# A change to a kernel

A Trainium2 kernel in Tile for eight cores. Each change is traced through the code before it is run; then its result is given, and at the end why.

## The kernel

This version passes the check below.

~~~python
from contextlib import ExitStack
from types import SimpleNamespace
import concourse.bass as bass
import concourse.tile as tile
from concourse import libnrt, masks, mybir
DT = mybir.dt
ALU = mybir.AluOpType
ACT = mybir.ActivationFunctionType
AX = mybir.AxisListType
N_CORES = 8
ALL = ("core_a", "core_b", "hbm")
def input_shard_spec():
    return {
        "x": (None, ALL, None),
        "ctx_2048": (None, ALL, None),
        "L0_xattn_ssm_kernel": (ALL, None),
        "L0_xattn_D": (ALL,),
        "L0_ffn_w1": (ALL, None),
        "L0_ffn_w2": (None, ALL),
    }
def kernel(tc: tile.TileContext, ins: dict, outs: list) -> None:
    nc = tc.nc
    x, ctx = ins["x"], ins["ctx_2048"]
    ker, dvec = ins["L0_xattn_ssm_kernel"], ins["L0_xattn_D"]
    w1, b1, w2, b2 = ins["L0_ffn_w1"], ins["L0_ffn_b1"], ins["L0_ffn_w2"], ins["L0_ffn_b2"]
    out = outs[0]
    bf, fp, hf = DT.bfloat16, DT.float32, DT.float16
    P, L, HID = 128, 512, 2048
    MAGIC = 1536.0
    TINY = 1e-28
    with (
        tc.sbuf_pool(name="const", bufs=1) as cp,
        tc.sbuf_pool(name="work", bufs=2) as wp,
        tc.tile_pool(name="dram", bufs=1, space=bass.MemoryType.DRAM) as dp,
        tc.psum_pool(name="ps_t", bufs=2) as ps_t,
        tc.psum_pool(name="ps_mm", bufs=2) as ps_mm,
        tc.psum_pool(name="ps_x", bufs=2) as ps_x,
        ExitStack() as head,
        ExitStack() as coll,
    ):
        head.enter_context(tc.manual_schedule())
        C = SimpleNamespace()
        A, B = 1, 0
        w1T = cp.tile([P, 8, 4, 256], bf, name="w1T")
        w2T = cp.tile([P, 8, 2, 512], bf, name="w2T")
        wst = cp.tile([P, 8, 2], fp, name="wst")
        gat = cp.tile([P, 2, 8, L], bf, name="gat")
        ctxn = cp.tile([P, 2, L], bf, name="ctxn")
        xn = cp.tile([P, 2, L], bf, name="xn")
        zk = cp.tile([1, 128], bf, name="zk")
        kpd = dp.tile([1, 256], bf, name="kpd")
        T = [cp.tile([P, 2, L], bf, name=f"T{t}") for t in range(2)]
        dB = cp.tile([P, 4], bf, name="dB")
        w1n = cp.tile([P, 2, L], bf, name="w1n")
        w2n = cp.tile([P, 4, 256], bf, name="w2n")
        b1r = cp.tile([P, HID], bf, name="b1r")
        b2r = cp.tile([P, L], bf, name="b2r")
        idb = cp.tile([P, P], bf, name="idb")
        idh = cp.tile([P, P], hf, name="idh")
        anti = cp.tile([P, P], bf, name="anti")
        ones = cp.tile([P, P], fp, name="ones")
        half = cp.tile([P, 1], fp, name="half")
        warm = cp.tile([P, 1], fp, name="warm")
        zz = cp.tile([P, L], bf, name="zz")
        iv2 = [cp.tile([P, P], bf, name=f"iv2{t}") for t in range(2)]
        kap = ker[:, :]
        def rows(src, t):
            return src[:, 16 * t : 16 * t + 16, :].rearrange("b c l -> c b l")
        nc.vector.memset(idb[:], 0.0)
        nc.vector.memset(half[:], -0.5)
        nc.vector.memset(zz[:], 0.0)
        nc.vector.memset(zk[:], 0.0)
        nc.sync.dma_start(out=ctxn[:, A, :], in_=rows(ctx, A))
        nc.scalar.dma_start(
            out=T[A][:], in_=bass.AP(kap.tensor, kap.offset + 2 * L - 127, [[1, P], [L, 2], [1, L]])
        )
        nc.sync.dma_start(out=dB[:], in_=dvec[:].partition_broadcast(P))
        nc.sync.dma_start(out=w1n[:], in_=w1[:, :].rearrange("(i p) d -> p i d", p=P))
        nc.scalar.activation(warm[:], half[:], ACT.Gelu)
        nc.gpsimd.affine_select(
            out=idb[:], in_=idb[:], compare_op=ALU.not_equal, fill=1.0, base=0,
            pattern=[[-1, P]], channel_multiplier=1,
        )
        nc.gpsimd.dma_start(out=xn[:, A, :], in_=rows(x, A))
        nc.gpsimd.dma_start(out=kpd[:, 128:256], in_=ker[0:1, 0:128])
        gf = gat[:].rearrange("p t r l -> p (t r l)").bitcast(fp)
        nc.gpsimd.memset(gf[:, 0:1536], 0.0)
        nc.scalar.copy(gf[:, 1536:3072], half[:].to_broadcast([P, 1536]))
        nc.sync.dma_start(out=w2n[:], in_=w2[:, :].rearrange("(i p) d -> p i d", p=P))
        nc.sync.dma_start(out=kpd[:, 0:128], in_=zk[:])
        nc.sync.dma_start(out=ctxn[:, B, :], in_=rows(ctx, B))
        nc.sync.dma_start(out=xn[:, B, :], in_=rows(x, B))
        nc.sync.dma_start(
            out=T[B][:, 1, :], in_=bass.AP(kap.tensor, kap.offset + L - 127, [[1, P], [1, L]])
        )
        nc.sync.dma_start(
            out=T[B][:, 0, 128:512], in_=bass.AP(kap.tensor, kap.offset + 1, [[1, P], [1, 384]])
        )
        nc.sync.dma_start(
            out=T[B][:, 0, 0:128], in_=bass.AP(kpd[:].tensor, kpd[:].offset + 1, [[1, P], [1, P]])
        )
        nc.vector.tensor_copy(idh[:], idb[:])
        ia = idb[:]
        nc.vector.tensor_copy(anti[:], bass.AP(ia.tensor, ia.offset + P - 1, [list(ia.ap[0]), [-1, P]]))
        nc.vector.memset(ones[:], 1.0)
        for t in range(2):
            nc.vector.memset(iv2[t][:], 0.0)
        nc.vector.memset(gf[:, 3072:4096], 0.0)
        def warmup(n):
            d = ps_x.tile([P, L], fp, name="dummy", tag="x1")
            for _ in range(n):
                nc.tensor.matmul(d[:], zz[:, 0:P], zz[:], start=True, stop=True)
        myw1 = cp.tile([P, 4, 256], bf, name="myw1")
        myw2 = cp.tile([P, 2, 512], bf, name="myw2")
        myst = cp.tile([P, 2], fp, name="myst")
        mys4 = cp.tile([P, 2, 2], fp, name="mys4")
        wmean = cp.tile([P, 2], fp, name="wmean")
        S = [{}, {}]
        x1s = [None, None]
        if True:
            def ctx_rev(t):
                cr = wp.tile([P, L], bf, name="cr")
                cb = ctxn[:, t, :]
                nc.vector.tensor_copy(cr[:], bass.AP(cb.tensor, cb.offset + L - 1, [list(cb.ap[0]), [-1, L]]))
                S[t]["cr"] = cr
            def ctx_tr(t):
                pk = ps_t.tile([P, 4, P], bf, name="pk", tag="pt")
                for m in range(4):
                    nc.tensor.transpose(pk[:, m, :], S[t]["cr"][:, (3 - m) * P : (4 - m) * P], idb[:])
                kx = wp.tile([P, 2, 4, 96], bf, name="kx")
                pkv = pk[:].rearrange("p m (h c) -> p h m c", h=2)
                nc.vector.tensor_copy(kx[:, :, :, 0:64], pkv)
                nc.scalar.copy(kx[:, :, :, 64:96], pkv[:, :, :, 0:32])
                S[t]["kx"] = kx
                S[t]["kv"] = wp.tile([P, 2, 4, 288], bf, name="kv")
            def kv_mul(t, m):
                kx, kv = S[t]["kx"], S[t]["kv"]
                if m == 4:
                    nc.vector.tensor_mul(kv[:, :, :, 256:288], kx[:, :, :, 0:32], kx[:, :, :, 32:64])
                    return
                kb = kx[:, 0, m, 0:64]
                pd = list(kb.ap[0])
                nc.vector.tensor_mul(
                    kv[:, :, m, 0:256].rearrange("p h (e c) -> p h e c", e=4),
                    bass.AP(kb.tensor, kb.offset, [pd, [384, 2], [0, 4], [1, 64]]),
                    bass.AP(kb.tensor, kb.offset, [pd, [384, 2], [8, 4], [1, 64]]),
                )
            def q_stats(t, st=None):
                mv = wp.tile([P, 2], fp, name="mv")
                rs = wp.tile([P, 1], fp, name="rs")
                if st is None:
                    st = wp.tile([P, 6], fp, name="st")
                    nc.vector.bn_stats(st[:], xn[:, t, :])
                nc.vector.bn_aggr(mv[:], st[:])
                nc.vector.tensor_scalar(rs[:], mv[:, 1:2], 1e-5, None, op0=ALU.add)
                nc.gpsimd.tensor_tensor(rs[:], rs[:], half[:], op=ALU.pow)
                S[t].update(mv=mv, rs=rs)
            def q_norm(t):
                qn = wp.tile([P, L], bf, name="qn")
                nc.vector.tensor_scalar(
                    qn[:], xn[:, t, :], S[t]["mv"][:, 0:1], S[t]["rs"][:], op0=ALU.subtract, op1=ALU.mult
                )
                S[t]["qn"] = qn
            def q_tr(t):
                pq = ps_t.tile([P, 4, P], bf, name="pq", tag="pt")
                for m in range(4):
                    nc.tensor.transpose(pq[:, m, :], S[t]["qn"][:, m * P : m * P + P], idb[:])
                S[t]["pq"] = pq
            def q_ext(t):
                qx = wp.tile([P, 4, 2, 128], bf, name="qx")
                pqv = S[t]["pq"][:].rearrange("p m (h c) -> p m h c", h=2)
                nc.vector.tensor_copy(qx[:, :, :, 0:64], pqv)
                nc.scalar.copy(qx[:, :, :, 64:120], pqv[:, :, :, 0:56])
                S[t]["qx"] = qx
            def t_mask(t):
                tv = T[t][:, :, 0:P]
                nc.gpsimd.affine_select(
                    out=tv, in_=tv, compare_op=ALU.is_ge, fill=0.0, base=-127,
                    pattern=[[0, 2], [1, P]], channel_multiplier=1,
                )
            def t_diag(t, eng):
                if eng is nc.vector:
                    for h in range(2):
                        eng.scalar_tensor_tensor(
                            T[t][:, h, 0:P], anti[:], dB[:, 2 * t + h : 2 * t + h + 1], T[t][:, h, 0:P],
                            op0=ALU.mult, op1=ALU.add,
                        )
                    return
                jd = wp.tile([P, 2, P], bf, name="jd")
                eng.tensor_mul(
                    jd[:],
                    anti[:].unsqueeze(1).to_broadcast([P, 2, P]),
                    dB[:, 2 * t : 2 * t + 2].unsqueeze(2).to_broadcast([P, 2, P]),
                )
                tv = T[t][:, :, 0:P]
                eng.tensor_add(tv, tv, jd[:])
            def conv(t, lb):
                kv = S[t]["kv"]
                y = ps_mm.tile([P, 2, 512], fp, name="y", tag="mm")
                for h in range(2):
                    for m in range(lb + 1):
                        d = lb - m
                        nc.tensor.matmul(
                            y[:, h, 0:288], T[t][:, h, P * d : P * d + P], kv[:, h, m, :],
                            start=(m == 0), stop=(m == lb),
                        )
                Y = wp.tile([P, 2, 5, 88], bf, name="Y", bufs=3)
                ye = y[:, :, 0:256].rearrange("p h (e c) -> p h e c", e=4)
                nc.scalar.copy(Y[:, :, 0:4, 24:88], ye)
                nc.scalar.copy(
                    Y[:, :, 4, 24:88].rearrange("p h (r c) -> p h r c", r=2),
                    y[:, :, 256:288].unsqueeze(2).to_broadcast([P, 2, 2, 32]),
                )
                nc.scalar.copy(Y[:, :, 1:4, 0:24], ye[:, :, 1:4, 40:64])
                S[t]["Y", lb] = Y
            def zmul(t, lb):
                Y, qx = S[t]["Y", lb], S[t]["qx"]
                Z = wp.tile([P, 8, 2, 64], bf, name="Z", bufs=3)
                qb, yb = qx[:, lb, 0, :], Y[:, 0, 0, :]
                qp, yp = list(qb.ap[0]), list(yb.ap[0])
                nc.vector.tensor_mul(
                    Z[:, 0:5, :, :],
                    bass.AP(yb.tensor, yb.offset + 24, [yp, [88, 5], [440, 2], [1, 64]]),
                    bass.AP(qb.tensor, qb.offset, [qp, [8, 5], [128, 2], [1, 64]]),
                )
                nc.vector.tensor_mul(
                    Z[:, 5:8, :, :],
                    bass.AP(yb.tensor, yb.offset + 88 + 16, [yp, [80, 3], [440, 2], [1, 64]]),
                    bass.AP(qb.tensor, qb.offset + 56, [qp, [-8, 3], [128, 2], [1, 64]]),
                )
                S[t]["Z", lb] = Z
            def dsum(t, lb):
                x1, Z = x1s[t], S[t]["Z", lb]
                xs = x1[:, lb * P : lb * P + P]
                for d in range(8):
                    nc.tensor.matmul(xs, Z[:, d, :, :], idb[:], start=(d == 0), stop=False)
                nc.tensor.matmul(xs, idb[:], xn[:, t, lb * P : lb * P + P], start=False, stop=True)
            def f_stats(t, part):
                lo, hi = ((0, 384), (384, 512))[part]
                s, x1 = S[t], x1s[t]
                if part == 0:
                    s["st2"] = wp.tile([P, 2, 6], fp, name="st2")
                    s["ext"] = wp.tile([P, 4], fp, name="ext")
                nc.vector.bn_stats(s["st2"][:, part, :], x1[:, lo:hi])
                nc.vector.tensor_reduce(s["ext"][:, 2 * part : 2 * part + 1], x1[:, lo:hi], axis=AX.X, op=ALU.max)
                if part == 1:
                    mv = wp.tile([P, 2], fp, name="mv2")
                    nc.vector.bn_aggr(mv[:], s["st2"][:])
                    kk = wp.tile([P, 1], fp, name="kk")
                    nc.vector.tensor_scalar(
                        kk[:], mv[:, 1:2], 512 * (1 + 1e-6), 512e-11, op0=ALU.mult, op1=ALU.add
                    )
                    nc.gpsimd.tensor_tensor(kk[:], kk[:], half[:], op=ALU.pow)
                    s.update(mv2=mv, kk=kk)
                nc.vector.tensor_reduce(
                    s["ext"][:, 2 * part + 1 : 2 * part + 2], x1[:, lo:hi], axis=AX.X, op=ALU.min
                )
            def f_scale(t):
                s = S[t]
                mv, kk = s["mv2"], s["kk"]
                nm = wp.tile([P, 1], fp, name="nm")
                nc.vector.tensor_scalar(nm[:], mv[:, 0:1], -1.0, None, op0=ALU.mult)
                dm = wp.tile([P, 4], fp, name="dm")
                nc.vector.tensor_scalar(dm[:], s["ext"][:], mv[:, 0:1], kk[:], op0=ALU.subtract, op1=ALU.mult)
                mc = wp.tile([P, 1], fp, name="mc")
                nc.vector.tensor_reduce(mc[:], dm[:], axis=AX.X, op=ALU.max, apply_absolute_value=True)
                nc.vector.tensor_scalar(mc[:], mc[:], 1e-5, 1.0 / 127, op0=ALU.max, op1=ALU.mult)
                rc = wp.tile([P, 1], fp, name="rc")
                nc.vector.reciprocal(rc[:], mc[:])
                sc = wp.tile([P, 1], fp, name="sc")
                nc.vector.tensor_mul(sc[:], rc[:], kk[:])
                bq = wp.tile([P, 1], fp, name="bq")
                nc.vector.tensor_scalar(bq[:], sc[:], nm[:], MAGIC, op0=ALU.mult, op1=ALU.add)
                s.update(mc=mc, sc=sc, bq=bq)
            def f_quant(t, act):
                s = S[t]
                q16 = wp.tile([P, L], hf, name="q16")
                if act:
                    nc.scalar.activation(q16[:], x1s[t][:], ACT.Identity, bias=s["bq"][:], scale=s["sc"][:])
                else:
                    nc.vector.tensor_scalar(q16[:], x1s[t][:], s["sc"][:], s["bq"][:], op0=ALU.mult, op1=ALU.add)
                s["q16"] = q16
            def f_tr(t):
                s = S[t]
                pq = ps_t.tile([P, 4, P], hf, name="pq2", tag="pt")
                for m in range(4):
                    nc.tensor.transpose(pq[:, m, :], s["q16"][:, m * P : m * P + P], idh[:])
                qT = wp.tile([P, 4, P], bf, name="qT")
                nc.vector.tensor_scalar(qT[:], pq[:], -MAGIC, None, op0=ALU.add)
                s["qT"] = qT
            def f_bias(t):
                s = S[t]
                de = wp.tile([P, 1], fp, name="de")
                nc.vector.tensor_mul(de[:], s["mc"][:], wmean[:, 0:1])
                iv = wp.tile([P, 1], fp, name="iv")
                nc.vector.reciprocal(iv[:], de[:])
                nc.vector.tensor_copy(iv2[t][:, 0:1], iv[:])
                nc.vector.tensor_tensor(iv2[t][:, 1:2], iv[:], iv2[t][:, 0:1], op=ALU.subtract)
                s["de"] = de
            def f_bias_tr(t):
                s = S[t]
                pv = ps_t.tile([P, P], bf, name="pv", tag="pt")
                nc.tensor.transpose(pv[:], iv2[t][:], idb[:])
                ivT = wp.tile([P, P], bf, name="ivT")
                nc.vector.tensor_copy(ivT[:], pv[:])
                s["ivT"] = ivT
            def f_res(t):
                xb = wp.tile([P, L], fp, name="xb")
                xc = wp.tile([P, L], fp, name="xc")
                nc.scalar.copy(xc[:], x1s[t][:])
                nc.gpsimd.tensor_add(xb[:], xc[:], b2r[:])
                S[t]["xb"] = xb
            def mm1(t, n, bias=True):
                s = S[t]
                if n == 0:
                    s["g"] = wp.tile([P, HID], bf, name="g")
                    s["ss4"] = wp.tile([P, 4], fp, name="ss4")
                if n % 2 == 0:
                    s["h"] = ps_mm.tile([P, 2, 512], fp, name="h", tag="mm")
                hh = s["h"][:, n % 2, :]
                for k in range(4):
                    nc.tensor.matmul(
                        hh, s["qT"][:, k, :], w1T[:, 2 * n : 2 * n + 2, k, :], start=(k == 0), stop=False
                    )
                if bias:
                    mm1b(t, n)
            def mm1b(t, n):
                s = S[t]
                hh = s["h"][:, n % 2, :]
                nc.tensor.matmul(hh, s["ivT"][:], b1r[:, n * 512 : n * 512 + 512], start=False, stop=True)
                gs = s["g"][:, n * 512 : n * 512 + 512]
                nc.scalar.activation(gs, hh, ACT.Gelu, scale=s["de"][:])
            def f_sq(t, n):
                s = S[t]
                sq = wp.tile([P, 512], bf, name="sq")
                nc.scalar.activation(
                    sq[:], s["g"][:, n * 512 : n * 512 + 512], ACT.Square, accum_out=s["ss4"][:, n : n + 1]
                )
            def f_max(t, n):
                s = S[t]
                gs = s["g"][:, n * 512 : n * 512 + 512]
                ab = wp.tile([P, 512], DT.uint16, name="ab")
                nc.vector.tensor_scalar(ab[:], gs.bitcast(DT.uint16), 0x7FFF, None, op0=ALU.bitwise_and)
                if n == 0:
                    s["fo"] = ab[:].bitcast(bf)
                else:
                    fo = wp.tile([P, 512], bf, name="fo")
                    nc.vector.tensor_tensor(fo[:], s["fo"], ab[:].bitcast(bf), op=ALU.max)
                    s["fo"] = fo[:]
            def f_max_end(t):
                s = S[t]
                f2 = wp.tile([P, 256], bf, name="f2")
                nc.vector.tensor_tensor(f2[:], s["fo"][:, 0:256], s["fo"][:, 256:512], op=ALU.max)
                am2 = wp.tile([P, 1], fp, name="am2")
                nc.vector.tensor_reduce(am2[:], f2[:], axis=AX.X, op=ALU.max)
                r2 = wp.tile([P, 1], fp, name="r2")
                nc.vector.tensor_scalar(
                    r2[:], am2[:], 1e-5 * (HID * 1e-6) ** 0.5, 1.0 / 127, op0=ALU.max, op1=ALU.mult
                )
                nc.vector.reciprocal(r2[:], r2[:])
                s.update(am2=am2, r2=r2)
                s["h16"] = wp.tile([P, HID], hf, name="h16")
            def f_hq(t, c):
                s = S[t]
                sl = slice(c * 1024, c * 1024 + 1024)
                nc.vector.tensor_scalar(
                    s["h16"][:, sl], s["g"][:, sl], s["r2"][:], MAGIC, op0=ALU.mult, op1=ALU.add
                )
            def f_d2(t):
                s = S[t]
                k2 = wp.tile([P, 1], fp, name="k2")
                nc.vector.tensor_reduce(k2[:], s["ss4"][:], axis=AX.X, op=ALU.add)
                nc.vector.tensor_scalar(k2[:], k2[:], HID * 1e-6, None, op0=ALU.add)
                nc.gpsimd.tensor_tensor(k2[:], k2[:], half[:], op=ALU.pow)
                s["k2"] = k2
            def f_d2b(t):
                s = S[t]
                m2 = wp.tile([P, 1], fp, name="m2")
                nc.vector.tensor_scalar(m2[:], s["am2"][:], s["k2"][:], 1e-5, op0=ALU.mult, op1=ALU.max)
                dd = wp.tile([P, 1], fp, name="dd")
                nc.vector.tensor_scalar(dd[:], m2[:], wmean[:, 1:2], 1.0 / 127, op0=ALU.mult, op1=ALU.mult)
                s["dd"] = dd
            def htrans(t, c):
                s = S[t]
                if c == 0:
                    s["hT"] = wp.tile([P, 16, P], bf, name="hT")
                ph = ps_t.tile([P, 4, P], hf, name="ph", tag="pt")
                for i in range(4):
                    m = 4 * c + i
                    nc.tensor.transpose(ph[:, i, :], s["h16"][:, m * P : m * P + P], idh[:])
                hs = s["hT"][:, 4 * c : 4 * c + 4, :]
                if c % 2 == 0:
                    nc.scalar.activation(hs, ph[:], ACT.Copy, bias=-MAGIC)
                else:
                    nc.vector.tensor_scalar(hs, ph[:], -MAGIC, None, op0=ALU.add)
            def mm2(t, lo, hi, ms):
                s = S[t]
                s["o"] = ps_mm.tile([P, 2, 512], fp, name="o", tag="mm")
                o = s["o"][:, 0, 0 : hi - lo]
                for m in ms:
                    nc.tensor.matmul(
                        o, s["hT"][:, m, :], w2T[:, m // 2, m % 2, lo:hi],
                        start=(m == 0), stop=(m == 15),
                    )
            def finish(t, lo, hi, sem):
                s = S[t]
                ob = wp.tile([P, hi - lo], bf, name="ob", bufs=3, tag="ob")
                nc.vector.scalar_tensor_tensor(
                    ob[:], s["o"][:, 0, 0 : hi - lo], s["dd"][:], s["xb"][:, lo:hi], op0=ALU.mult, op1=ALU.add
                )
                for arm in tc.SwitchCoreId([mybir.EngineType.Pool]):
                    me = arm.logical % 8
                    phys = [
                        libnrt.logical_to_physical_core_id(r, arm.node_id_4, trn_type="TRN2")
                        for r in range(arm.logical - me, arm.logical - me + 8)
                    ]
                    em = [libnrt.get_dma_mask_from_physical(ph, phys[0]) for ph in phys]
                    if me:
                        pa = libnrt.PhysicalAddress.from_phys(phys[0])
                        C.cc.remote_dma(
                            gat[:, t, me, lo:hi], ob[:], remote_sem=sem,
                            pid=pa.pnc, routing_id=arm.pa.rid, dma_engine_mask=em[me],
                        )
                    else:
                        n = sum(bin(mk).count("1") for mk in em[1:])
                        C.cc.wait_inc(sem, n, acquire=[gat[:, t, 1:8, lo:hi]])
                nc.scalar.dma_start(out=out[:, 16 * t : 16 * t + 16, lo:hi].rearrange("b c l -> c b l"), in_=ob[:])
                for r in range(1, 8):
                    c0 = 32 * r + 16 * t
                    eng = nc.gpsimd if r % 2 else nc.sync
                    eng.dma_start(out=out[:, c0 : c0 + 16, lo:hi].rearrange("b c l -> c b l"), in_=gat[:, t, r, lo:hi])
            def wtrans1(j):
                pt = ps_t.tile([P, 2, 256], bf, name="pt", tag="pt")
                for d in range(2):
                    for i in range(2):
                        nc.tensor.transpose(
                            pt[:, d, i * P : i * P + P], w1n[:, i, (2 * j + d) * P : (2 * j + d + 1) * P], idb[:]
                        )
                nc.scalar.activation(myw1[:, 2 * j : 2 * j + 2, :], pt[:], ACT.Sign)
            def send1():
                return C.cc.remote_dma_broadcast_einops(
                    w1T[:], myw1[:], remote_sem=C.sems[0], repeat="R p a b -> S p R a b"
                )
            def wabs(i, c):
                sv = (w1n, w2n)[i][:].rearrange("p a b -> p (a b)")
                asc = wp.tile([P, 512], bf, name="asc")
                nc.scalar.activation(
                    asc[:], sv[:, 512 * c : 512 * c + 512], ACT.Abs, accum_out=mys4[:, i, c : c + 1]
                )
            def wstat():
                pm = ps_t.tile([P, 4], fp, name="pm", tag="pt")
                nc.tensor.matmul(pm[:], ones[:], mys4[:].rearrange("p a b -> p (a b)"), start=True, stop=True)
                nc.vector.tensor_reduce(myst[:], pm[:].rearrange("p (a b) -> p a b", a=2), axis=AX.X, op=ALU.add)
                return C.cc.remote_dma_broadcast_einops(
                    wst[:], myst[:], remote_sem=C.sems[2], repeat="R p a -> S p R a"
                )
            def wmeans():
                nc.gpsimd.tensor_add(wst[:, 0:4, :], wst[:, 0:4, :], wst[:, 4:8, :])
                nc.gpsimd.tensor_add(wst[:, 0:2, :], wst[:, 0:2, :], wst[:, 2:4, :])
                nc.gpsimd.tensor_add(wst[:, 0, :], wst[:, 0, :], wst[:, 1, :])
                nc.gpsimd.tensor_scalar(wmean[:], wst[:, 0, :], 1.0 / (HID * L), TINY, op0=ALU.mult, op1=ALU.max)
            def wtrans2(i):
                pt = ps_t.tile([P, 512], bf, name="pt", tag="pt")
                for o in range(4):
                    nc.tensor.transpose(pt[:, o * P : o * P + P], w2n[:, o, i * P : i * P + P], idb[:])
                nc.scalar.activation(myw2[:, i, :], pt[:], ACT.Sign)
            def send2():
                return C.cc.remote_dma_broadcast_einops(
                    w2T[:], myw2[:], remote_sem=C.sems[1], repeat="R p a b -> S p R a b"
                )
            warmup(5)
            ctx_rev(A)
            ctx_tr(A)
            t_mask(A)
            t_diag(A, nc.gpsimd)
            stA = wp.tile([P, 6], fp, name="st")
            nc.vector.bn_stats(stA[:], xn[:, A, :])
            kv_mul(A, 4)
            q_stats(A, stA)
            warmup(4)
            kv_mul(A, 0)
            kv_mul(A, 1)
            C.cc = coll.enter_context(
                tc.collective(
                    replica_groups=[list(range(N_CORES))],
                    shared_outs=[w1T[:], w2T[:], wst[:], gat[:]],
                    sems=6,
                )
            )
            C.sems = C.cc.sems
            nc.gpsimd.memset(b1r[:].bitcast(fp), 0.0)
            conv(A, 0)
            q_norm(A)
            q_tr(A)
            q_ext(A)
            conv(A, 1)
            kv_mul(A, 2)
            zmul(A, 0)
            ctx_rev(B)
            stB = wp.tile([P, 6], fp, name="st")
            nc.vector.bn_stats(stB[:], xn[:, B, :])
            t_mask(B)
            t_diag(B, nc.gpsimd)
            head.close()
            actreg = ExitStack()
            actreg.enter_context(tc.manual_schedule(engines={mybir.EngineType.Activation, mybir.EngineType.Pool}))
            x1s[A] = ps_x.tile([P, L], fp, name="x1", tag="x1")
            x1s[B] = ps_x.tile([P, L], fp, name="x1", tag="x1")
            wtrans1(0)
            kv_mul(A, 3)
            conv(A, 2)
            wtrans1(1)
            i1 = send1()
            zmul(A, 1)
            dsum(A, 0)
            conv(A, 3)
            q_stats(B, stB)
            ctx_tr(B)
            wabs(0, 0)
            zmul(A, 2)
            dsum(A, 1)
            q_norm(B)
            q_tr(B)
            kv_mul(B, 0)
            kv_mul(B, 4)
            conv(B, 0)
            dsum(A, 2)
            zmul(A, 3)
            kv_mul(B, 1)
            q_ext(B)
            wabs(0, 1)
            conv(B, 1)
            dsum(A, 3)
            kv_mul(B, 2)
            zmul(B, 0)
            wabs(1, 0)
            conv(B, 2)
            kv_mul(B, 3)
            dsum(B, 0)
            zmul(B, 1)
            f_stats(A, 0)
            f_stats(A, 1)
            wabs(1, 1)
            conv(B, 3)
            dsum(B, 1)
            zmul(B, 2)
            f_scale(A)
            i3 = wstat()
            f_quant(A, True)
            dsum(B, 2)
            zmul(B, 3)
            f_tr(A)
            f_stats(B, 0)
            dsum(B, 3)
            f_stats(B, 1)
            C.cc.wait_inc(C.sems[2], i3, acquire=[wst[:]])
            wmeans()
            f_scale(B)
            f_bias(A)
            f_bias_tr(A)
            f_quant(B, True)
            wtrans2(0)
            wtrans2(1)
            nc.gpsimd.dma_start(out=b1r[0:2, :], in_=b1[:].partition_broadcast(2))
            nc.gpsimd.dma_start(out=b2r[:], in_=b2[:].partition_broadcast(P))
            i2 = send2()
            C.cc.wait_inc(C.sems[0], i1, acquire=[w1T[:]])
            C.cc.wait_inc(C.sems[1], i2, acquire=[w2T[:]])
            actreg.close()
            mm1(A, 0, False)
            mm1(A, 1, False)
            mm1b(A, 0)
            mm1b(A, 1)
            f_bias(B)
            f_sq(A, 0)
            f_sq(A, 1)
            f_max(A, 0)
            mm1(A, 2)
            f_sq(A, 2)
            f_tr(B)
            f_bias_tr(B)
            f_max(A, 1)
            mm1(A, 3)
            f_sq(A, 3)
            f_max(A, 2)
            f_max(A, 3)
            mm1(B, 0)
            f_sq(B, 0)
            f_max_end(A)
            f_hq(A, 0)
            f_hq(A, 1)
            mm1(B, 1)
            f_sq(B, 1)
            f_d2(A)
            f_max(B, 0)
            htrans(A, 0)
            htrans(A, 1)
            mm1(B, 2)
            f_sq(B, 2)
            f_max(B, 1)
            f_d2b(A)
            htrans(A, 2)
            htrans(A, 3)
            mm1(B, 3)
            f_sq(B, 3)
            f_max(B, 2)
            f_max(B, 3)
            f_max_end(B)
            f_hq(B, 0)
            f_hq(B, 1)
            f_res(A)
            mm2(A, 0, 512, range(16))
            f_d2(B)
            f_res(B)
            htrans(B, 0)
            htrans(B, 1)
            f_d2b(B)
            htrans(B, 2)
            htrans(B, 3)
            finish(A, 0, 512, C.sems[3])
            mm2(B, 0, 256, range(16))
            finish(B, 0, 256, C.sems[4])
            mm2(B, 256, 512, range(16))
            finish(B, 256, 512, C.sems[5])
            coll.close()
~~~

## The check

Each version is built for the chip and then run in the instruction-level simulator with its race detector on. The run must end, and the outputs must be finite and agree with the reference within bounds. A version can fail by a data race, a semaphore race, a deadlock, NaN or inf, wrong values, a read of memory that it has not written, or a refusal by the build. The simulator fills memory that was never written with NaN and refuses most reads of bytes that still belong to an earlier tile. Tile gives a tile its slot at its first write; tiles of one tag take their slots in the order in which the code first writes them, while other ready work may be reordered; a deadlock over slots is found when the kernel is built. The race detector takes semaphore waits and drains, with what follows from them, as order. Queue order serves between TensorE's matmuls and transposes, except in the row-tile case below; on another engine it does not order a compute instruction's write after an earlier compute instruction's read, whatever the distance. It also counts as data races, when nothing orders them, two engines on one PSUM bank and 32-partition quadrant, reads included; two matmuls from different row tiles of one tiling mode into one bank and quadrant; and two Pool instructions in which different Q7 cores both read or both write the same 16 partitions, the cores being counted from each operand's start partition. A wait on an engine's compute instruction covers its earlier compute instructions. Most reads of SBUF or PSUM bytes last written under another tensor's name are refused, padding included.

## Change 1, to the kernel above

~~~diff
--- before.py
+++ after.py
@@ -27,7 +27,8 @@
     bf, fp, hf = DT.bfloat16, DT.float32, DT.float16
     P, L, HID = 128, 512, 2048
     MAGIC = 1536.0
-    TINY = 1e-28
+    FL = 1e-5 / 127
+    TINY = 1e-28 * FL
     with (
         tc.sbuf_pool(name="const", bufs=1) as cp,
         tc.sbuf_pool(name="work", bufs=2) as wp,
@@ -60,6 +61,9 @@
         anti = cp.tile([P, P], bf, name="anti")
         ones = cp.tile([P, P], fp, name="ones")
         half = cp.tile([P, 1], fp, name="half")
+        plush = cp.tile([P, 1], fp, name="plush")
+        mone = cp.tile([P, 1], fp, name="mone")
+        magic = cp.tile([P, 1], fp, name="magic")
         warm = cp.tile([P, 1], fp, name="warm")
         zz = cp.tile([P, L], bf, name="zz")
         iv2 = [cp.tile([P, P], bf, name=f"iv2{t}") for t in range(2)]
@@ -102,7 +106,10 @@
         nc.vector.tensor_copy(idh[:], idb[:])
         ia = idb[:]
         nc.vector.tensor_copy(anti[:], bass.AP(ia.tensor, ia.offset + P - 1, [list(ia.ap[0]), [-1, P]]))
-        nc.vector.memset(ones[:], 1.0)
+        nc.vector.memset(ones[:], FL / (HID * L))
+        nc.vector.memset(plush[:], 0.5)
+        nc.vector.memset(mone[:], -1.0)
+        nc.vector.memset(magic[:], MAGIC)
         for t in range(2):
             nc.vector.memset(iv2[t][:], 0.0)
         nc.vector.memset(gf[:, 3072:4096], 0.0)
@@ -114,14 +121,14 @@
         myw2 = cp.tile([P, 2, 512], bf, name="myw2")
         myst = cp.tile([P, 2], fp, name="myst")
         mys4 = cp.tile([P, 2, 2], fp, name="mys4")
-        wmean = cp.tile([P, 2], fp, name="wmean")
+        wmean = cp.tile([P, 3], fp, name="wmean")
         S = [{}, {}]
         x1s = [None, None]
         if True:
-            def ctx_rev(t):
+            def ctx_rev(t, eng=nc.vector):
                 cr = wp.tile([P, L], bf, name="cr")
                 cb = ctxn[:, t, :]
-                nc.vector.tensor_copy(cr[:], bass.AP(cb.tensor, cb.offset + L - 1, [list(cb.ap[0]), [-1, L]]))
+                eng.tensor_copy(cr[:], bass.AP(cb.tensor, cb.offset + L - 1, [list(cb.ap[0]), [-1, L]]))
                 S[t]["cr"] = cr
             def ctx_tr(t):
                 pk = ps_t.tile([P, 4, P], bf, name="pk", tag="pt")
@@ -133,14 +140,14 @@
                 nc.scalar.copy(kx[:, :, :, 64:96], pkv[:, :, :, 0:32])
                 S[t]["kx"] = kx
                 S[t]["kv"] = wp.tile([P, 2, 4, 288], bf, name="kv")
-            def kv_mul(t, m):
+            def kv_mul(t, m, eng=nc.vector):
                 kx, kv = S[t]["kx"], S[t]["kv"]
                 if m == 4:
-                    nc.vector.tensor_mul(kv[:, :, :, 256:288], kx[:, :, :, 0:32], kx[:, :, :, 32:64])
+                    eng.tensor_mul(kv[:, :, :, 256:288], kx[:, :, :, 0:32], kx[:, :, :, 32:64])
                     return
                 kb = kx[:, 0, m, 0:64]
                 pd = list(kb.ap[0])
-                nc.vector.tensor_mul(
+                eng.tensor_mul(
                     kv[:, :, m, 0:256].rearrange("p h (e c) -> p h e c", e=4),
                     bass.AP(kb.tensor, kb.offset, [pd, [384, 2], [0, 4], [1, 64]]),
                     bass.AP(kb.tensor, kb.offset, [pd, [384, 2], [8, 4], [1, 64]]),
@@ -235,50 +242,35 @@
                 for d in range(8):
                     nc.tensor.matmul(xs, Z[:, d, :, :], idb[:], start=(d == 0), stop=False)
                 nc.tensor.matmul(xs, idb[:], xn[:, t, lb * P : lb * P + P], start=False, stop=True)
-            def f_stats(t, part):
-                lo, hi = ((0, 384), (384, 512))[part]
+            def f_stats(t):
                 s, x1 = S[t], x1s[t]
-                if part == 0:
-                    s["st2"] = wp.tile([P, 2, 6], fp, name="st2")
-                    s["ext"] = wp.tile([P, 4], fp, name="ext")
-                nc.vector.bn_stats(s["st2"][:, part, :], x1[:, lo:hi])
-                nc.vector.tensor_reduce(s["ext"][:, 2 * part : 2 * part + 1], x1[:, lo:hi], axis=AX.X, op=ALU.max)
-                if part == 1:
-                    mv = wp.tile([P, 2], fp, name="mv2")
-                    nc.vector.bn_aggr(mv[:], s["st2"][:])
-                    kk = wp.tile([P, 1], fp, name="kk")
-                    nc.vector.tensor_scalar(
-                        kk[:], mv[:, 1:2], 512 * (1 + 1e-6), 512e-11, op0=ALU.mult, op1=ALU.add
-                    )
-                    nc.gpsimd.tensor_tensor(kk[:], kk[:], half[:], op=ALU.pow)
-                    s.update(mv2=mv, kk=kk)
-                nc.vector.tensor_reduce(
-                    s["ext"][:, 2 * part + 1 : 2 * part + 2], x1[:, lo:hi], axis=AX.X, op=ALU.min
-                )
+                st = wp.tile([P, 6], fp, name="st2")
+                mv = wp.tile([P, 2], fp, name="mv2")
+                ik = wp.tile([P, 1], fp, name="ik")
+                xc = wp.tile([P, L], fp, name="xc")
+                nc.vector.bn_stats(st[:], x1[:])
+                nc.vector.bn_aggr(mv[:], st[:])
+                nc.vector.tensor_scalar(
+                    ik[:], mv[:, 1:2], FL * FL * 512 * (1 + 1e-6), FL * FL * 512e-11, op0=ALU.mult, op1=ALU.add
+                )
+                nc.scalar.activation(xc[:], x1[:], ACT.Identity, bias=mv[:, 0:1], scale=-1.0)
+                nc.gpsimd.tensor_tensor(ik[:], ik[:], plush[:], op=ALU.pow)
+                s.update(mv2=mv, ik=ik, xc=xc)
             def f_scale(t):
                 s = S[t]
-                mv, kk = s["mv2"], s["kk"]
-                nm = wp.tile([P, 1], fp, name="nm")
-                nc.vector.tensor_scalar(nm[:], mv[:, 0:1], -1.0, None, op0=ALU.mult)
-                dm = wp.tile([P, 4], fp, name="dm")
-                nc.vector.tensor_scalar(dm[:], s["ext"][:], mv[:, 0:1], kk[:], op0=ALU.subtract, op1=ALU.mult)
-                mc = wp.tile([P, 1], fp, name="mc")
-                nc.vector.tensor_reduce(mc[:], dm[:], axis=AX.X, op=ALU.max, apply_absolute_value=True)
-                nc.vector.tensor_scalar(mc[:], mc[:], 1e-5, 1.0 / 127, op0=ALU.max, op1=ALU.mult)
+                am = wp.tile([P, 1], fp, name="am")
+                nc.vector.tensor_reduce(am[:], s["xc"][:], axis=AX.X, op=ALU.max, apply_absolute_value=True)
+                nc.vector.tensor_scalar(am[:], am[:], 1.0 / 127, s["ik"][:], op0=ALU.mult, op1=ALU.max)
                 rc = wp.tile([P, 1], fp, name="rc")
-                nc.vector.reciprocal(rc[:], mc[:])
-                sc = wp.tile([P, 1], fp, name="sc")
-                nc.vector.tensor_mul(sc[:], rc[:], kk[:])
-                bq = wp.tile([P, 1], fp, name="bq")
-                nc.vector.tensor_scalar(bq[:], sc[:], nm[:], MAGIC, op0=ALU.mult, op1=ALU.add)
-                s.update(mc=mc, sc=sc, bq=bq)
+                nc.vector.reciprocal(rc[:], am[:])
+                s["rc"] = rc
             def f_quant(t, act):
                 s = S[t]
                 q16 = wp.tile([P, L], hf, name="q16")
                 if act:
-                    nc.scalar.activation(q16[:], x1s[t][:], ACT.Identity, bias=s["bq"][:], scale=s["sc"][:])
+                    nc.scalar.activation(q16[:], s["xc"][:], ACT.Identity, bias=magic[:], scale=s["rc"][:])
                 else:
-                    nc.vector.tensor_scalar(q16[:], x1s[t][:], s["sc"][:], s["bq"][:], op0=ALU.mult, op1=ALU.add)
+                    nc.vector.tensor_scalar(q16[:], s["xc"][:], s["rc"][:], MAGIC, op0=ALU.mult, op1=ALU.add)
                 s["q16"] = q16
             def f_tr(t):
                 s = S[t]
@@ -286,16 +278,19 @@
                 for m in range(4):
                     nc.tensor.transpose(pq[:, m, :], s["q16"][:, m * P : m * P + P], idh[:])
                 qT = wp.tile([P, 4, P], bf, name="qT")
-                nc.vector.tensor_scalar(qT[:], pq[:], -MAGIC, None, op0=ALU.add)
+                if t == A:
+                    nc.scalar.activation(qT[:], pq[:], ACT.Copy, bias=-MAGIC)
+                else:
+                    nc.vector.tensor_scalar(qT[:], pq[:], -MAGIC, None, op0=ALU.add)
                 s["qT"] = qT
             def f_bias(t):
                 s = S[t]
+                iv = wp.tile([P, 1], fp, name="iv")
                 de = wp.tile([P, 1], fp, name="de")
-                nc.vector.tensor_mul(de[:], s["mc"][:], wmean[:, 0:1])
-                iv = wp.tile([P, 1], fp, name="iv")
-                nc.vector.reciprocal(iv[:], de[:])
-                nc.vector.tensor_copy(iv2[t][:, 0:1], iv[:])
-                nc.vector.tensor_tensor(iv2[t][:, 1:2], iv[:], iv2[t][:, 0:1], op=ALU.subtract)
+                nc.gpsimd.tensor_scalar(iv[:], s["ik"][:], s["rc"][:], wmean[:, 2:3], op0=ALU.mult, op1=ALU.mult)
+                nc.gpsimd.tensor_copy(iv2[t][:, 0:1], iv[:])
+                nc.gpsimd.tensor_tensor(iv2[t][:, 1:2], iv[:], iv2[t][:, 0:1], op=ALU.subtract)
+                nc.gpsimd.tensor_tensor(de[:], iv[:], mone[:], op=ALU.pow)
                 s["de"] = de
             def f_bias_tr(t):
                 s = S[t]
@@ -305,19 +300,20 @@
                 nc.vector.tensor_copy(ivT[:], pv[:])
                 s["ivT"] = ivT
             def f_res(t):
+                s = S[t]
+                xa = wp.tile([P, L], fp, name="xa")
                 xb = wp.tile([P, L], fp, name="xb")
-                xc = wp.tile([P, L], fp, name="xc")
-                nc.scalar.copy(xc[:], x1s[t][:])
-                nc.gpsimd.tensor_add(xb[:], xc[:], b2r[:])
-                S[t]["xb"] = xb
+                nc.gpsimd.tensor_scalar(xa[:], s["xc"][:], s["mv2"][:, 0:1], None, op0=ALU.subtract)
+                nc.gpsimd.tensor_tensor(xb[:], b2r[:], xa[:], op=ALU.subtract)
+                s["xb"] = xb
             def mm1(t, n, bias=True):
                 s = S[t]
                 if n == 0:
                     s["g"] = wp.tile([P, HID], bf, name="g")
-                    s["ss4"] = wp.tile([P, 4], fp, name="ss4")
+                    s["ss4"] = wp.tile([P, 2], fp, name="ss4")
                 if n % 2 == 0:
-                    s["h"] = ps_mm.tile([P, 2, 512], fp, name="h", tag="mm")
-                hh = s["h"][:, n % 2, :]
+                    s["h", n // 2] = ps_mm.tile([P, 2, 512], fp, name="h", tag="mm")
+                hh = s["h", n // 2][:, n % 2, :]
                 for k in range(4):
                     nc.tensor.matmul(
                         hh, s["qT"][:, k, :], w1T[:, 2 * n : 2 * n + 2, k, :], start=(k == 0), stop=False
@@ -326,15 +322,15 @@
                     mm1b(t, n)
             def mm1b(t, n):
                 s = S[t]
-                hh = s["h"][:, n % 2, :]
+                hh = s["h", n // 2][:, n % 2, :]
                 nc.tensor.matmul(hh, s["ivT"][:], b1r[:, n * 512 : n * 512 + 512], start=False, stop=True)
                 gs = s["g"][:, n * 512 : n * 512 + 512]
                 nc.scalar.activation(gs, hh, ACT.Gelu, scale=s["de"][:])
             def f_sq(t, n):
                 s = S[t]
-                sq = wp.tile([P, 512], bf, name="sq")
+                sq = wp.tile([P, 1024], bf, name="sq")
                 nc.scalar.activation(
-                    sq[:], s["g"][:, n * 512 : n * 512 + 512], ACT.Square, accum_out=s["ss4"][:, n : n + 1]
+                    sq[:], s["g"][:, n * 1024 : n * 1024 + 1024], ACT.Square, accum_out=s["ss4"][:, n : n + 1]
                 )
             def f_max(t, n):
                 s = S[t]
@@ -378,7 +374,7 @@
                 m2 = wp.tile([P, 1], fp, name="m2")
                 nc.vector.tensor_scalar(m2[:], s["am2"][:], s["k2"][:], 1e-5, op0=ALU.mult, op1=ALU.max)
                 dd = wp.tile([P, 1], fp, name="dd")
-                nc.vector.tensor_scalar(dd[:], m2[:], wmean[:, 1:2], 1.0 / 127, op0=ALU.mult, op1=ALU.mult)
+                nc.vector.tensor_scalar(dd[:], m2[:], wmean[:, 1:2], 1.0 / (127 * FL), op0=ALU.mult, op1=ALU.mult)
                 s["dd"] = dd
             def htrans(t, c):
                 s = S[t]
@@ -395,8 +391,9 @@
                     nc.vector.tensor_scalar(hs, ph[:], -MAGIC, None, op0=ALU.add)
             def mm2(t, lo, hi, ms):
                 s = S[t]
-                s["o"] = ps_mm.tile([P, 2, 512], fp, name="o", tag="mm")
-                o = s["o"][:, 0, 0 : hi - lo]
+                if ms[0] == 0:
+                    s["o"] = ps_x.tile([P, 512], fp, name="o", tag="x1")
+                o = s["o"][:, 0 : hi - lo]
                 for m in ms:
                     nc.tensor.matmul(
                         o, s["hT"][:, m, :], w2T[:, m // 2, m % 2, lo:hi],
@@ -406,7 +403,7 @@
                 s = S[t]
                 ob = wp.tile([P, hi - lo], bf, name="ob", bufs=3, tag="ob")
                 nc.vector.scalar_tensor_tensor(
-                    ob[:], s["o"][:, 0, 0 : hi - lo], s["dd"][:], s["xb"][:, lo:hi], op0=ALU.mult, op1=ALU.add
+                    ob[:], s["o"][:, 0 : hi - lo], s["dd"][:], s["xb"][:, lo:hi], op0=ALU.mult, op1=ALU.add
                 )
                 for arm in tc.SwitchCoreId([mybir.EngineType.Pool]):
                     me = arm.logical % 8
@@ -436,7 +433,7 @@
                         nc.tensor.transpose(
                             pt[:, d, i * P : i * P + P], w1n[:, i, (2 * j + d) * P : (2 * j + d + 1) * P], idb[:]
                         )
-                nc.scalar.activation(myw1[:, 2 * j : 2 * j + 2, :], pt[:], ACT.Sign)
+                nc.scalar.activation(myw1[:, 2 * j : 2 * j + 2, :], pt[:], ACT.Sign, scale=-1.0)
             def send1():
                 return C.cc.remote_dma_broadcast_einops(
                     w1T[:], myw1[:], remote_sem=C.sems[0], repeat="R p a b -> S p R a b"
@@ -448,17 +445,19 @@
                     asc[:], sv[:, 512 * c : 512 * c + 512], ACT.Abs, accum_out=mys4[:, i, c : c + 1]
                 )
             def wstat():
-                pm = ps_t.tile([P, 4], fp, name="pm", tag="pt")
-                nc.tensor.matmul(pm[:], ones[:], mys4[:].rearrange("p a b -> p (a b)"), start=True, stop=True)
-                nc.vector.tensor_reduce(myst[:], pm[:].rearrange("p (a b) -> p a b", a=2), axis=AX.X, op=ALU.add)
+                pm = ps_t.tile([P, 2], fp, name="pm", tag="pt")
+                for c in range(2):
+                    nc.tensor.matmul(pm[:], ones[:], mys4[:, :, c], start=(c == 0), stop=(c == 1))
+                nc.scalar.copy(myst[:], pm[:])
                 return C.cc.remote_dma_broadcast_einops(
                     wst[:], myst[:], remote_sem=C.sems[2], repeat="R p a -> S p R a"
                 )
             def wmeans():
                 nc.gpsimd.tensor_add(wst[:, 0:4, :], wst[:, 0:4, :], wst[:, 4:8, :])
                 nc.gpsimd.tensor_add(wst[:, 0:2, :], wst[:, 0:2, :], wst[:, 2:4, :])
-                nc.gpsimd.tensor_add(wst[:, 0, :], wst[:, 0, :], wst[:, 1, :])
-                nc.gpsimd.tensor_scalar(wmean[:], wst[:, 0, :], 1.0 / (HID * L), TINY, op0=ALU.mult, op1=ALU.max)
+                nc.gpsimd.tensor_scalar(wst[:, 0, :], wst[:, 0, :], TINY, None, op0=ALU.max)
+                nc.gpsimd.tensor_add(wmean[:, 0:2], wst[:, 0, :], wst[:, 1, :])
+                nc.gpsimd.tensor_tensor(wmean[:, 2:3], wmean[:, 0:1], mone[:], op=ALU.pow)
             def wtrans2(i):
                 pt = ps_t.tile([P, 512], bf, name="pt", tag="pt")
                 for o in range(4):
@@ -489,6 +488,8 @@
             )
             C.sems = C.cc.sems
             nc.gpsimd.memset(b1r[:].bitcast(fp), 0.0)
+            wabs(0, 0)
+            wabs(0, 1)
             conv(A, 0)
             q_norm(A)
             q_tr(A)
@@ -511,12 +512,13 @@
             conv(A, 2)
             wtrans1(1)
             i1 = send1()
+            nc.sync.dma_start(out=b1r[0:2, :], in_=b1[:].partition_broadcast(2))
+            nc.sync.dma_start(out=b2r[:], in_=b2[:].partition_broadcast(P))
             zmul(A, 1)
             dsum(A, 0)
             conv(A, 3)
             q_stats(B, stB)
             ctx_tr(B)
-            wabs(0, 0)
             zmul(A, 2)
             dsum(A, 1)
             q_norm(B)
@@ -527,99 +529,96 @@
             dsum(A, 2)
             zmul(A, 3)
             kv_mul(B, 1)
+            kv_mul(B, 2, nc.gpsimd)
+            kv_mul(B, 3, nc.gpsimd)
             q_ext(B)
-            wabs(0, 1)
             conv(B, 1)
             dsum(A, 3)
-            kv_mul(B, 2)
             zmul(B, 0)
             wabs(1, 0)
+            f_stats(A)
             conv(B, 2)
-            kv_mul(B, 3)
             dsum(B, 0)
+            wabs(1, 1)
+            f_scale(A)
             zmul(B, 1)
-            f_stats(A, 0)
-            f_stats(A, 1)
-            wabs(1, 1)
+            f_quant(A, True)
             conv(B, 3)
+            i3 = wstat()
             dsum(B, 1)
+            f_tr(A)
             zmul(B, 2)
-            f_scale(A)
-            i3 = wstat()
-            f_quant(A, True)
+            wtrans2(0)
+            wtrans2(1)
+            i2 = send2()
             dsum(B, 2)
             zmul(B, 3)
-            f_tr(A)
-            f_stats(B, 0)
+            actreg.enter_context(tc.manual_schedule(engines={mybir.EngineType.PE}))
             dsum(B, 3)
-            f_stats(B, 1)
+            C.cc.wait_inc(C.sems[0], i1, acquire=[w1T[:]])
+            C.cc.wait_inc(C.sems[1], i2, acquire=[w2T[:]])
             C.cc.wait_inc(C.sems[2], i3, acquire=[wst[:]])
+            f_stats(B)
+            mm1(A, 0, False)
+            mm1(A, 1, False)
+            f_scale(B)
             wmeans()
-            f_scale(B)
             f_bias(A)
             f_bias_tr(A)
             f_quant(B, True)
-            wtrans2(0)
-            wtrans2(1)
-            nc.gpsimd.dma_start(out=b1r[0:2, :], in_=b1[:].partition_broadcast(2))
-            nc.gpsimd.dma_start(out=b2r[:], in_=b2[:].partition_broadcast(P))
-            i2 = send2()
-            C.cc.wait_inc(C.sems[0], i1, acquire=[w1T[:]])
-            C.cc.wait_inc(C.sems[1], i2, acquire=[w2T[:]])
-            actreg.close()
-            mm1(A, 0, False)
-            mm1(A, 1, False)
+            mm1(A, 2, False)
             mm1b(A, 0)
             mm1b(A, 1)
             f_bias(B)
-            f_sq(A, 0)
-            f_sq(A, 1)
-            f_max(A, 0)
-            mm1(A, 2)
-            f_sq(A, 2)
+            f_res(A)
+            f_res(B)
             f_tr(B)
             f_bias_tr(B)
+            actreg.close()
+            preg = ExitStack()
+            preg.enter_context(tc.manual_schedule(engines={mybir.EngineType.PE}))
+            f_sq(A, 0)
+            f_max(A, 0)
             f_max(A, 1)
+            mm1b(A, 2)
+            f_max(A, 2)
             mm1(A, 3)
-            f_sq(A, 3)
-            f_max(A, 2)
             f_max(A, 3)
-            mm1(B, 0)
-            f_sq(B, 0)
             f_max_end(A)
             f_hq(A, 0)
             f_hq(A, 1)
+            mm1(B, 0)
+            f_sq(A, 1)
+            f_max(B, 0)
+            f_d2(A)
             mm1(B, 1)
-            f_sq(B, 1)
-            f_d2(A)
-            f_max(B, 0)
+            f_sq(B, 0)
+            f_max(B, 1)
             htrans(A, 0)
+            mm1(B, 2)
+            f_max(B, 2)
             htrans(A, 1)
-            mm1(B, 2)
-            f_sq(B, 2)
-            f_max(B, 1)
+            htrans(A, 2)
             f_d2b(A)
-            htrans(A, 2)
+            mm1(B, 3)
+            f_max(B, 3)
             htrans(A, 3)
-            mm1(B, 3)
-            f_sq(B, 3)
-            f_max(B, 2)
-            f_max(B, 3)
             f_max_end(B)
             f_hq(B, 0)
             f_hq(B, 1)
-            f_res(A)
-            mm2(A, 0, 512, range(16))
+            mm2(A, 0, 512, range(12))
+            f_sq(B, 1)
             f_d2(B)
-            f_res(B)
             htrans(B, 0)
             htrans(B, 1)
-            f_d2b(B)
+            mm2(A, 0, 512, range(12, 16))
+            finish(A, 0, 512, C.sems[3])
             htrans(B, 2)
             htrans(B, 3)
-            finish(A, 0, 512, C.sems[3])
+            f_d2b(B)
             mm2(B, 0, 256, range(16))
             finish(B, 0, 256, C.sems[4])
             mm2(B, 256, 512, range(16))
             finish(B, 256, 512, C.sems[5])
+            preg.close()
             coll.close()
~~~

### Trace

1. Hunks in order.
 - Constants: `FL = 1e-5 / 127`, `TINY` scaled by it. New [P,1] fp32 tiles `plush`, `mone`, `magic`, memset by VectorE. `ones` becomes `FL / (HID * L)`. `wmean` grows to 3 columns.
 - `ctx_rev` and `kv_mul` take an engine.
 - `f_stats` becomes one part and writes `xc` = mean − x1. `f_scale` uses `am`, `ik`, `rc`. `f_quant` reads `xc`. `f_tr(A)` uses ScalarE.
 - `f_bias`, `f_res` move to Pool. `h` is keyed by n // 2. `f_sq` is 1024 wide; `ss4` is [P,2].
 - `dd` divides by FL. `o` moves to `ps_x`, tag `x1`, split in m. `wtrans1` negates its sign.
 - `wstat` accumulates two matmuls; `wmeans` is rewritten.
 - Schedule: earlier `wabs`, `send2` and waits; bias loads on `nc.sync`; `kv_mul(B,2)` and `(B,3)` on Pool; PE in manual order; `preg`.

2. Does the algebra hold? Formerly mc = max(absmax·kk, 1e-5)/127. Now am = max(absmax/127, ik), with ik = sqrt(FL²·(512·var·(1+1e-6) + 512e-11)) = FL/kk, so am = mc/kk. Formerly de = mc·mean|w|. Now iv = ik·rc·`wmean[:, 2:3]` = (FL/kk)·(kk/mc)/(FL·mean|w|) = 1/(mc·mean|w|), and de = iv^-1. These agree. `dd` uses `wmean[:, 1:2]` = FL·mean with factor `1.0 / (127 * FL)`, which cancels. `ones` has no other reader than `wstat`.

3. Signs. `xc` = mean − x1, so q is negated; `ACT.Sign, scale=-1.0` negates w1, so the product is unchanged. The bias row b1·iv has its own sign and is unaffected. q16 lies in 1536 ± 127, where fp16 steps by 1, and rounding to even around an even 1536 is symmetric. `f_res`: xa = xc − mean = −x1, and xb = b2r − xa = b2r + x1, as before.

4. Underflow or inf? FL ≈ 7.87e-8; TINY ≈ 7.9e-36 is a normal fp32, its inverse 1.3e35 is finite. FL²·512e-11 ≈ 3.2e-23. `ones` ≈ 7.5e-14. The floor is applied to `wst[:, 0, :]` before the last add, whose other term is non-negative, so the sum is never zero. This closes E for these paths.

5. `wstat`: `mys4[:, :, c]` is [P,2] with step 2, one column per weight; c = 0 starts and c = 1 stops one group in `pm`, giving the sum over c that the old reduce gave. `nc.scalar.copy(myst[:], pm[:])` is fp32 out of PSUM. All four `mys4` columns are written: `wabs(0,0)`, `(0,1)` before `conv(A, 0)`, then `(1,0)` and `(1,1)`, all before `wstat`. w1n was loaded by an earlier sync DMA.

6. First writers. `plush`, `mone`, `magic` are memset in the head region. `wmean` columns 0:2 come from the add and column 2 from the pow; only then does `f_bias` read column 2. `iv2` is memset whole, then columns 0 and 1 are written. `xc`, `mv2`, `ik` are written in `f_stats(t)` before `f_scale(t)` and `f_res(t)`. `ss4[:, 0:2]` is written by `f_sq(t, 0)` and `f_sq(t, 1)`; each follows the Gelu pieces it reads: `f_sq(A,0)` after `mm1b(A,1)`, `f_sq(A,1)` after `mm1(A,3)`, `f_sq(B,0)` after `mm1(B,1)`, `f_sq(B,1)` after `mm1(B,3)`. `f_d2(t)` follows both.

7. Operands on Pool: `f_bias`, `f_res`, `wmeans` and `kv_mul` name only SBUF tiles. The Trainium skill's PSUM page says GpSimd cannot touch PSUM; x1 itself is read in `f_stats` by VectorE and ScalarE, and Pool gets `xc`. All start at partition 0, so core k keeps its own 16 partitions in successive Pool instructions. `kv_mul` APs have a partition dim and three free dims.

8. Could VectorE and ScalarE collide on x1's bank? `bn_stats(st[:], x1[:])` reads, then `bn_aggr` makes `mv`, which the ScalarE pass takes as bias. The second reader therefore waits through data. `am` then comes from SBUF. No collision.

9. Slots of tag `x1`, two buffers: dummy, dummy, x1A, x1B, oA, oB, oB'. oA takes x1A's slot; x1A's last reader is the `xc` pass in `f_stats(A)`. oB follows x1B likewise; oB' needs oA, read in `finish(A...)` earlier in the code. `mm2(A, 0, 512, range(12, 16))` has ms[0] = 12 and reuses `s["o"]`; start only at m = 0, stop at 15. Nothing else writes that bank between them: the transposes go to `ps_t`.

10. Slots of `mm`, two buffers of two banks: yB2, yB3, hA0, hA1, hB0, hB1. hA0 (`mm1(A,0,False)`) follows the copies of yB2; hA1 (`mm1(A,2,False)`) those of yB3. hB0 at `mm1(B,0)` needs Gelu A0 and A1, both earlier; hB1 at `mm1(B,2)` needs Gelu A2 and A3, also earlier. Open groups are A0 in bank 0 and A1 in bank 1 of one tile, and A2 in the other tile, so no `start` clears another's bits. PSUM total: 2 + 4 + 2 = 8 banks.

11. Slots of `pt`: pkB, pqB, pm, pq2A, w2 pair, pvA, pq2B, pvB, ph. Each takes the slot of the tile two before, whose readers (for pqB, `q_ext(B)`) come earlier in the code. Tags `xc`, `mv2`, `ik`, `rc` have one tile per t and two slots. `Y` and `Z`, three slots: YB2 needs `zmul(A,1+2)`, i.e. YA3's zmul, which precedes `conv(B, 2)`. Correction: three buffers back from YB2 is YA3, so the waiting reader is `zmul(A, 3)`; it precedes `conv(B, 2)`.

12. Cycles between manual queues? Pool: send1, pow of `q_stats(B)`, `kv_mul(B,2)` and `(B,3)`, pow(A), stats send, send2, three waits, pow(B), `wmeans`, `f_bias(A)`. Every send precedes every wait on each core, and sends need only earlier ScalarE work. ScalarE stops at `f_quant(A)` for rc(A), which needs dsum(A,3) and Pool's pow(A), neither behind a later ScalarE line. PE: dsum(B,3), mm1 A0/A1 after sems[0], the pv transpose after `wmeans`, then A2; pow(B) needs dsum(B,3), which is first. Program order is a legal order for all engines.

13. Bias DMAs now on `nc.sync`. The Trainium skill's DMA page says a cast needs SWDGE, so would b1 or b2 be cast into bf16 `b1r`/`b2r`? Their dtype is not printed. `dvec`, w1, ctx and x go by `nc.sync` into bf16 tiles without a cast, which makes bf16 likely for b1 too; it remains unproved. `b1r` rows 0:2 are overwritten after the Pool memset, a write-after-write Tile orders.

14. `actreg.enter_context(tc.manual_schedule(engines={mybir.EngineType.PE}))` nests in an open manual region on disjoint engines; both leave by `actreg.close()` in reverse order. The builder's rule for nesting is not in the printed lines. `preg` closes before `coll`.

15. Space: `sq` grows by 1 KiB × 2, `xa` adds 2 KiB × 2; small growth.

16. Weighing. Values, first writes, slots and waits close. The riskiest new access is ScalarE's read of x1 beside `bn_stats`, closed by `bias=mv[:, 0:1]`. What remains open is the DMA dtype and the nesting, both build refusals if anything. The forecast is a pass.

Verdict before the run: it passes the check (chance of passing: 80 in 100).

### Result

The version passed the check.

## Why change 1 passed

A near version read memory that it had not written, or went out of bounds:

~~~text
concourse.bass_interp.WorkerFailure: Worker process crashed during simulation: 2 (exit code 1), 3 (exit code 1), 4 (exit code 1), 5 (exit code 1), 6 (exit code 1), 7 (exit code 1), 8 (exit code 1)
Worker 2 raised RuntimeError: Attempt to read data for psum tensor h_558 (id: 25) accessed memory that's potentially conflicting with
- y_440 (line 206, id: 18)
(The other workers' errors are in this exception's `raised`, and on stderr.)
~~~

From that version to this one:

~~~diff
--- before.py
+++ after.py
@@ -313,6 +313,6 @@
                     s["ss4"] = wp.tile([P, 2], fp, name="ss4")
                 if n % 2 == 0:
-                    s["h"] = ps_mm.tile([P, 2, 512], fp, name="h", tag="mm")
-                hh = s["h"][:, n % 2, :]
+                    s["h", n // 2] = ps_mm.tile([P, 2, 512], fp, name="h", tag="mm")
+                hh = s["h", n // 2][:, n % 2, :]
                 for k in range(4):
                     nc.tensor.matmul(
@@ -323,5 +323,5 @@
             def mm1b(t, n):
                 s = S[t]
-                hh = s["h"][:, n % 2, :]
+                hh = s["h", n // 2][:, n % 2, :]
                 nc.tensor.matmul(hh, s["ivT"][:], b1r[:, n * 512 : n * 512 + 512], start=False, stop=True)
                 gs = s["g"][:, n * 512 : n * 512 + 512]
~~~

The easiest place to break is the new order on the Gelu matmuls. `mm1(A, 2, False)` now runs before `mm1b(A, 0)` and `mm1b(A, 1)`, so two `h` tiles of A are open at once. With one key `s["h"]`, that call replaces the first tile. `mm1b(A, 0)` would then add its bias row to, and Gelu would read, bank 0 of the second tile, where the k-sum of n = 2 stands. `mm1b(A, 1)` would address bank 1 of the second tile, which nothing has yet written: `mm1(A, 3)` comes later and the slot last held a conv output `y`.

The near version's message fits exactly: a read of `h_558` touched bytes that still belong to `y_440`. Likely the reader is the matmul of `mm1b(A, 1)` itself: with `start=False` it adds to what stands in columns 0:288 of the bank, where the conv's matmuls left the written bits set, and those bytes are still those of `y`. The message does not name the instruction.

The lines that keep it right are `s["h", n // 2] = ps_mm.tile(...)` and `hh = s["h", n // 2][:, n % 2, :]` in both `mm1` and `mm1b`: n = 0, 1 keep the first tile, n = 2, 3 the second. The rule on earlier tiles' bytes comes from the stated check and the message; the wrong tile comes from the code.

On a chip. No chip run of this version is shown, and a pass in the simulator leaves that open.

The trace in hindsight. The forecast was right. Step 10 decided it, by placing A0 and A1 in one tile and A2 in the other, though it never quoted the key `n // 2` that makes this so. The final step named ScalarE's read of x1 as the riskiest access; the near version's run points to the `h` key instead. Step 11's "`zmul(A,1+2)`" is only a clumsy way to write `zmul(A, 3)`, the reader that its last sentence names. Step 12 is false in "sends need only earlier ScalarE work": `finish` sends `ob`, written by VectorE, and `send1` also needs the transposes of `wtrans1`. Its "Every send precedes every wait on each core" also leaves out `finish`, whose sends come after the three `wait_inc` calls. It is false, too, in listing "three waits" in Pool's queue: `wait_inc` by default only announces a count and holds no engine, and this core's later accesses of `w1T`, `w2T` and `wst` wait for it. The doubts on the bias DMA's dtype and on the nested `manual_schedule`, which rested on lines not printed, are settled for the build by the pass.

To carry over. When a reordering lets a second tile be taken under a Python dictionary key before the first tile's last use, check that every later lookup, here in `mm1b`, still returns the tile its index belongs to.
